# A change to a kernel

A Trainium2 kernel in raw Bass. Each change is traced through the code before it is run; then its result is given, and at the end why.

## The inputs

The reference program's inputs, by name, type and shape:

~~~text
L0_attn_input_embeddings: float32 [8, 256, 128]
L0_attn_token_ids: int32 [2, 256]
L0_attn_w_qkv: float32 [384, 128]
L0_attn_b_qkv: float32 [384]
L0_attn_w_out: float32 [128, 128]
L0_attn_b_out: float32 [128]
L0_ffn_fc1_A: float32 [32, 128, 64]
L0_ffn_fc1_B: float32 [32, 64, 512]
L0_ffn_fc2_A: float32 [32, 512, 64]
L0_ffn_fc2_B: float32 [32, 64, 128]
L0_ffn_fc1_logits: float32 [32]
L0_ffn_fc2_logits: float32 [32]
~~~

## The kernel

This version passes the check below.

~~~python
from contextlib import ExitStack
import concourse.bass as bass
from concourse import mybir
F32 = mybir.dt.float32
BF16 = mybir.dt.bfloat16
ALU = mybir.AluOpType
ACT = mybir.ActivationFunctionType
AX = mybir.AxisListType
P = 128
B, S, D = 8, 256, 128
H, HD = 16, 8
WIN = 16
HALO = WIN // 2
QB = 32
KW = QB + WIN
NQ = 4
BLOCKS = S // QB
HALF = BLOCKS // 2
NWIN = BLOCKS + 1
XW = NWIN * QB
TILES = S // P
F = 512
FI = F // P
NP, R = 32, 64
CH = NP * R // P
KK = P // R
GT = 4
GROUPS = B * TILES // GT
EPS = 1e-5
SCALE = float(HD) ** -0.5
def block_kernel(nc, x, xt, w_qk_t, w_v_t, b_qkv, w_out_t, b_out, a1_t, b1, a2_t, b2, lg1, lg2, eye, band, qmask, out):
    x_v = x.rearrange("b (t p) d -> p (b t) d", p=P)
    out_v = out.rearrange("b (t p) d -> p (b t) d", p=P)
    a1_v = a1_t.rearrange("(c p) d -> p c d", p=P)
    b1_v = b1.rearrange("(c p) f -> p c f", p=P)
    a2_v = a2_t.rearrange("(c p) f -> p c f", p=P)
    b2_v = b2.rearrange("(c p) o -> p c o", p=P)
    with ExitStack() as ctx:
        def sb(name, shape, dt=F32):
            return ctx.enter_context(nc.sbuf_tensor(name, shape, dt))
        def sem(name):
            return ctx.enter_context(nc.semaphore(name))
        ident = sb("ident", [P, P])
        ident_bf = sb("ident_bf", [P, P], BF16)
        band_f = sb("band_f", [P, 3, KW])
        band_bf = sb("band_bf", [P, 3, NQ, KW], BF16)
        qm = sb("qm", [P, NQ])
        wqkT = sb("wqkT", [P, 2, D])
        wvT = sb("wvT", [P, NQ, NQ * HD])
        woutT = sb("woutT", [P, D])
        bqkv = sb("bqkv", [P, 3])
        bqm = sb("bqm", [P, NQ])
        bout = sb("bout", [P, D])
        row_bias = sb("row_bias", [P, D])
        xT = sb("xT", [P, XW])
        qx = sb("qx", [P, BLOCKS, NQ, QB])
        kx = sb("kx", [P, NQ, S + WIN])
        vx = sb("vx", [P, NWIN, NQ, NQ, HD + 1])
        top = sb("top", [P, 2, HALF * NQ])
        pr = sb("pr", [P, 2, HALF * NQ, 2 * QB])
        pT = sb("pT", [P, 2, HALF, NQ, 2, QB])
        rden = sb("rden", [P, BLOCKS * NQ])
        cx = sb("cx", [P, BLOCKS, NQ * HD])
        cT = sb("cT", [P, BLOCKS, QB])
        z = sb("z", [P, TILES, D])
        stats = sb("stats", [P, TILES, 6])
        mv = sb("mv", [P, TILES, 2])
        rstd = sb("rstd", [P, TILES])
        x1 = sb("x1", [P, TILES, D])
        xr = sb("xr", [P, B * TILES, D])
        x1_all = sb("x1_all", [P, B * TILES, D])
        x1T = sb("x1T", [P, B * S])
        lg = sb("lg", [P, 2, NP])
        lmax = sb("lmax", [P, 2])
        lsh = sb("lsh", [P, 2, NP])
        lexp = sb("lexp", [P, 2, NP])
        lsum = sb("lsum", [P, 2])
        linv = sb("linv", [P, 2])
        wcol = sb("wcol", [P, 2, CH])
        a1s = sb("a1s", [P, CH, D])
        a1w = sb("a1w", [P, CH, D])
        b1s = sb("b1s", [P, CH, F])
        a2s = sb("a2s", [P, CH, F])
        b2s = sb("b2s", [P, CH, D])
        b2w = sb("b2w", [P, CH, D])
        w1 = sb("w1", [P, FI, P])
        w2 = sb("w2", [P, FI, D])
        hT = sb("hT", [P, FI, GT * P])
        zz = sb("zz", [P, GT, D])
        stats2 = sb("stats2", [P, GT, 6])
        mv2 = sb("mv2", [P, GT, 2])
        rstd2 = sb("rstd2", [P, GT])
        yo = sb("yo", [P, GT, D])
        warm = sb("warm", [P, 1])
        epsc = sb("epsc", [P, GT])
        halfc = sb("halfc", [P, GT])
        ps = ctx.enter_context(nc.psum_tensor("ps", [P, 8, 512], F32))
        def scores_ps(u):
            return ps[:, 2 * u:2 * u + 2, 0:2 * NQ * KW]
        qk_ps = ps[:, 4, :]
        x1T_ps = ps[:, 5, 0:S]
        v_ps = ps[:, 6, 0:NWIN * NQ * HD]
        cx_ps = ps[:, 7, 0:BLOCKS * NQ * (HD + 1)]
        y_ps = ps[:, 5, S:S + TILES * D]
        w1_ps = ps[:, 4, :]
        w2_ps = [ps[:, i, 0:D] for i in range(FI)]
        h_ps = [ps[:, 0, :], ps[:, 1, :], ps[:, 2, :], ps[:, 3, :]]
        ff_ps = ps[:, 6, :]
        x_loaded = sem("x_loaded")
        wqk_loaded = sem("wqk_loaded")
        wv_loaded = sem("wv_loaded")
        wout_loaded = sem("wout_loaded")
        resid_loaded = sem("resid_loaded")
        ident_loaded = sem("ident_loaded")
        band_loaded = sem("band_loaded")
        biases_loaded = sem("biases_loaded")
        logits_loaded = sem("logits_loaded")
        bout_loaded = sem("bout_loaded")
        parts_loaded = [sem(f"parts_loaded{n}") for n in range(4)]
        stored = sem("stored")
        xT_cleared = sem("xT_cleared")
        cleared = sem("cleared")
        vx_cleared = sem("vx_cleared")
        consts_made = sem("consts_made")
        warmed = sem("warmed")
        bqm_made = sem("bqm_made")
        rowb_ready = sem("rowb_ready")
        rowb_made = sem("rowb_made")
        lg_step = sem("lg_step")
        lg_exp = sem("lg_exp")
        wcol_made = sem("wcol_made")
        x_biased = sem("x_biased")
        qk_ready = sem("qk_ready")
        qk_placed = sem("qk_placed")
        v_ready = sem("v_ready")
        v_placed = sem("v_placed")
        scored = sem("scored")
        max_found = sem("max_found")
        shifted = sem("shifted")
        exp_done = sem("exp_done")
        p_turned = sem("p_turned")
        attended = sem("attended")
        den_inverted = sem("den_inverted")
        normalised = sem("normalised")
        cx_turned = sem("cx_turned")
        y_ready = sem("y_ready")
        z_added = sem("z_added")
        stats_made = sem("stats_made")
        mv_made = sem("mv_made")
        rstd_made = sem("rstd_made")
        x1_made = sem("x1_made")
        x1_kept = sem("x1_kept")
        x1_turned = sem("x1_turned")
        x1T_copied = sem("x1T_copied")
        a1_scaled = sem("a1_scaled")
        b2_scaled = sem("b2_scaled")
        w1_ready = sem("w1_ready")
        w2_ready = sem("w2_ready")
        w1_copied = sem("w1_copied")
        w2_copied = sem("w2_copied")
        h_ready = sem("h_ready")
        h_done = sem("h_done")
        ff_ready = sem("ff_ready")
        zz_made = sem("zz_made")
        stats2_made = sem("stats2_made")
        mv2_made = sem("mv2_made")
        rstd2_made = sem("rstd2_made")
        yo_made = sem("yo_made")
        block = ctx.enter_context(nc.Block())
        def over_batches(eng, batch):
            batch(0, first=True)
            batch(1)
            with eng.Fori(2, B - 1) as b:
                batch(b)
            batch(B - 1, last=True)
        @block.sync
        def _(sp):
            sp.dma_start(wqkT[:, :, :], w_qk_t.rearrange("d (n m) -> d n m", n=2)).then_inc(wqk_loaded, 16)
            sp.wait_ge(xT_cleared, 1)
            sp.dma_start(xT[:, HALO:HALO + S], xt[:, 0, :]).then_inc(x_loaded, 16)
            sp.dma_start(wvT[:, :, :], w_v_t.rearrange("d (u e) -> d u e", u=NQ)).then_inc(wv_loaded, 16)
            sp.dma_start(band_f[:, :, :], band).then_inc(band_loaded, 16)
            sp.dma_start(woutT[:, :], w_out_t).then_inc(wout_loaded, 16)
            sp.dma_start(xr[:, :, :], x_v).then_inc(resid_loaded, 16)
            def batch(b, first=False, last=False):
                if not last:
                    sp.wait_ge(v_ready, b + 1)
                    sp.dma_start(xT[:, HALO:HALO + S], xt[:, bass.ds(b + 1, 1), :].rearrange("d a s -> d (a s)"))\
                      .then_inc(x_loaded, 16)
                cs = bass.ds(b * (CH // B), CH // B)
                if not first:
                    for n in range(4):
                        sp.wait_ge(parts_loaded[n], 16 * b)
                sp.dma_start(a1s[:, cs, :], a1_v[:, cs, :]).then_inc(parts_loaded[0], 16)
                sp.dma_start(b1s[:, cs, :], b1_v[:, cs, :]).then_inc(parts_loaded[1], 16)
                sp.dma_start(a2s[:, cs, :], a2_v[:, cs, :]).then_inc(parts_loaded[2], 16)
                sp.dma_start(b2s[:, cs, :], b2_v[:, cs, :]).then_inc(parts_loaded[3], 16)
            over_batches(sp, batch)
            with sp.Fori(0, GROUPS) as g:
                sp.wait_ge(yo_made, GT * (g + 1))
                sp.dma_start(out_v[:, bass.ds(g * GT, GT), :], yo[:, :, :]).then_inc(stored, 16)
            sp.wait_ge(stored, 16 * GROUPS)
        @block.tensor
        def _(pe):
            def project(b):
                pe.wait_ge(x_loaded, 16 * (b + 1))
                for n in range(2):
                    mm = pe.matmul(qk_ps[:, n * S:(n + 1) * S], wqkT[:, n, :], xT[:, HALO:HALO + S],
                                   start=True, stop=True)
                mm.then_inc(qk_ready, 1)
            def values(b):
                if not (isinstance(b, int) and b == 0):
                    pe.wait_ge(v_placed, NQ * b)
                for m in range(NWIN):
                    for u in range(NQ):
                        mm = pe.matmul(v_ps[QB * u:QB * (u + 1), m * NQ * HD:(m + 1) * NQ * HD],
                                       xT[:, m * QB:(m + 1) * QB], wvT[:, u, :], start=True, stop=True)
                mm.then_inc(v_ready, 1)
            def scores(b):
                pe.wait_ge(qk_placed, 8 * (b + 1))
                for u in range(2):
                    for n in range(HALF):
                        m = u * HALF + n
                        o = scores_ps(u)[:, n // 2, (n % 2) * NQ * KW:(n % 2 + 1) * NQ * KW]
                        kind = 0 if m == 0 else 2 if m == BLOCKS - 1 else 1
                        pe.matmul(o, qx[:, m, :, :], kx[:, :, m * QB:m * QB + KW],
                                  start=True, stop=False)
                        mm = pe.matmul(o, ident_bf[:, :], band_bf[:, kind, :, :], start=False, stop=True)
                        if n % 2 == 1:
                            mm.then_inc(scored, 1)
            def attend(b):
                pe.wait_ge(v_placed, 4 * (b + 1))
                for u in range(2):
                    for n in range(HALF):
                        if n == 0:
                            pe.wait_ge(p_turned, 3 * b + u + 1)
                        if u == 1 and n == 2:
                            pe.wait_ge(p_turned, 3 * b + 3)
                        m = u * HALF + n
                        for j in range(NQ):
                            o = cx_ps[QB * j:QB * (j + 1), m * NQ * (HD + 1):(m + 1) * NQ * (HD + 1)]
                            for w in range(2):
                                mm = pe.matmul(o, pT[:, u, n, j, w, :], vx[:, m + w, j, :, :],
                                               start=(w == 0), stop=(w == 1))
                mm.then_inc(attended, 1)
            def project_out(b):
                if not (isinstance(b, int) and b == 0):
                    pe.wait_ge(x1T_copied, b)
                pe.wait_ge(cx_turned, b + 1)
                for t in range(TILES):
                    mm = pe.matmul(y_ps[:, t * D:(t + 1) * D], cT[:, t * HALF:(t + 1) * HALF, :],
                                   woutT[:, :], start=True, stop=True)
                mm.then_inc(y_ready, 1)
            def turn_x1(b):
                pe.wait_ge(x1_made, 2 * b + 2)
                for t in range(TILES):
                    mm = pe.transpose(x1T_ps[:, t * P:(t + 1) * P], x1[:, t, :], ident[:, :])
                mm.then_inc(x1_turned, 1)
            pe.wait_ge(wqk_loaded, 16)
            project(0)
            pe.wait_ge(wv_loaded, 16)
            values(0)
            pe.wait_ge(biases_loaded, 32)
            pe.wait_ge(wout_loaded, 16)
            pe.matmul(ps[:, 0, 0:D], bqkv[:, 2:3].broadcast_to([P, P]), woutT[:, :],
                      start=True, stop=True).then_inc(rowb_ready, 1)
            pe.wait_ge(ident_loaded, 16)
            pe.wait_ge(consts_made, 2)
            pe.wait_ge(cleared, 3)
            pe.wait_ge(rowb_made, 1)
            def batch(b, first=False, last=False):
                scores(b)
                if not (isinstance(b, int) and b < 2):
                    turn_x1(b - 2)
                if not last:
                    project(b + 1)
                if not first:
                    project_out(b - 1)
                if not last:
                    values(b + 1)
                attend(b)
            over_batches(pe, batch)
            turn_x1(B - 2)
            for n in range(2):
                pe.wait_ge(parts_loaded[n], 16 * B)
            pe.wait_ge(a1_scaled, B)
            for c in range(CH):
                mm = pe.matmul(w1_ps, a1w[:, c, :], b1s[:, c, :], start=(c == 0), stop=(c == CH - 1))
            mm.then_inc(w1_ready, 1)
            project_out(B - 1)
            pe.wait_ge(parts_loaded[2], 16 * B)
            pe.wait_ge(b2_scaled, B)
            for i in range(FI):
                for c in range(CH):
                    mm = pe.matmul(w2_ps[i], a2s[:, c, i * P:(i + 1) * P], b2w[:, c, :],
                                   start=(c == 0), stop=(c == CH - 1))
                mm.then_inc(w2_ready, 1)
                if i == FI // 2 - 1:
                    turn_x1(B - 1)
            pe.wait_ge(w1_copied, 1)
            def ff_out(g, i):
                pe.wait_ge(h_done, FI * g + i + 1)
                for t in range(GT):
                    mm = pe.matmul(ff_ps[:, t * D:(t + 1) * D], hT[:, i, t * P:(t + 1) * P], w2[:, i, :],
                                   start=(i == 0 and t == 0), stop=(i == FI - 1), skip_group_check=True)
                return mm
            def group(g, first=False):
                for i in range(FI):
                    if first:
                        pe.wait_ge(w2_copied, i + 1)
                    pe.matmul(h_ps[i], w1[:, i, :], x1T[:, bass.ds(g * GT * P, GT * P)],
                              start=True, stop=True).then_inc(h_ready, 1)
                    if i == 1 and first:
                        pe.wait_ge(w2_copied, FI)
                    if i == 1 and not first:
                        pe.wait_ge(zz_made, g)
                    if i >= 1:
                        ff_out(g, i - 1)
                ff_out(g, FI - 1).then_inc(ff_ready, 1)
            group(0, first=True)
            pe.wait_ge(x1T_copied, B)
            with pe.Fori(1, GROUPS) as g:
                group(g)
        @block.scalar
        def _(act):
            act.dma_start(bqkv[:, :], b_qkv).then_inc(biases_loaded, 16)
            act.dma_start(qm[:, :], qmask).then_inc(biases_loaded, 16)
            act.wait_ge(xT_cleared, 1)
            act.activation(warm[:, :], xT[:, 0:1], ACT.Exp).then_inc(warmed, 1)
            act.dma_start(ident[:, :], eye).then_inc(ident_loaded, 16)
            act.dma_start(bout[:, :], b_out.rearrange("(a n) -> a n", a=1).broadcast_to([P, D]))\
               .then_inc(bout_loaded, 16)
            act.dma_start(lg[:, 0, :], lg1.rearrange("(a n) -> a n", a=1).broadcast_to([P, NP]))\
               .then_inc(logits_loaded, 16)
            act.dma_start(lg[:, 1, :], lg2.rearrange("(a n) -> a n", a=1).broadcast_to([P, NP]))\
               .then_inc(logits_loaded, 16)
            def place_qk(b):
                act.wait_ge(qk_ready, b + 1)
                for u in range(NQ):
                    act.activation(qx[:, :, u, :], qk_ps[:, 0:S].rearrange("p (m q) -> p m q", q=QB), ACT.Identity, bias=bqm[:, u:u + 1],
                                   scale=qm[:, u:u + 1]).then_inc(qk_placed, 1)
                for j in range(NQ):
                    r = slice(QB * j, QB * (j + 1))
                    act.activation(kx[r, j, HALO:HALO + S], qk_ps[r, S:2 * S], ACT.Identity,
                                   bias=bqkv[r, 1:2]).then_inc(qk_placed, 1)
            def place_v(b):
                act.wait_ge(v_ready, b + 1)
                for u in range(NQ):
                    r = slice(QB * u, QB * (u + 1))
                    act.activation(vx[r, :, :, u, 0:HD],
                                   v_ps[r, :].rearrange("p (m j d) -> p m j d", m=NWIN, j=NQ),
                                   ACT.Copy).then_inc(v_placed, 1)
            def exponentials(b, u):
                act.wait_ge(shifted, 2 * b + u + 1)
                act.activation(pr[:, u, :, 0:KW], pr[:, u, :, 0:KW], ACT.Exp).then_inc(exp_done, 1)
            def copy_x1T(b):
                act.wait_ge(x1_turned, b + 1)
                act.activation(x1T[:, bass.ds(b * S, S)], x1T_ps, ACT.Copy).then_inc(x1T_copied, 1)
            act.wait_ge(cleared, 3)
            act.wait_ge(bqm_made, 1)
            place_qk(0)
            act.wait_ge(vx_cleared, 5)
            place_v(0)
            act.wait_ge(lg_step, 2)
            act.activation(lexp[:, :, :], lsh[:, :, :], ACT.Exp).then_inc(lg_exp, 1)
            def batch(b, first=False, last=False):
                exponentials(b, 0)
                if not (isinstance(b, int) and b < 2):
                    copy_x1T(b - 2)
                exponentials(b, 1)
                if not last:
                    place_qk(b + 1)
                    act.wait_ge(attended, b + 1)
                    place_v(b + 1)
            over_batches(act, batch)
            copy_x1T(B - 2)
            for i in range(FI):
                act.wait_ge(w2_ready, i + 1)
                act.activation(w2[:, i, :], w2_ps[i], ACT.Copy).then_inc(w2_copied, 1)
                if i == FI // 2 - 1:
                    copy_x1T(B - 1)
            def gelu(g, first=False):
                for i in range(FI):
                    act.wait_ge(h_ready, FI * g + i + 1)
                    if i == 0 and not first:
                        act.wait_ge(ff_ready, g)
                    act.activation(hT[:, i, :], h_ps[i], ACT.Gelu_apprx_tanh).then_inc(h_done, 1)
            gelu(0, first=True)
            with act.Fori(1, GROUPS) as g:
                gelu(g)
        @block.vector
        def _(dve):
            dve.memset(xT[:, :], 0.0).then_inc(xT_cleared, 1)
            dve.memset(kx[:, :, :], 0.0).then_inc(cleared, 1)
            dve.memset(pr[:, 0, :, KW:], 0.0).then_inc(cleared, 1)
            dve.memset(pr[:, 1, :, KW:], 0.0).then_inc(cleared, 1)
            dve.wait_ge(vx_cleared, 1)
            for u in range(NQ):
                dve.memset(vx[QB * u:QB * (u + 1), :, :, u, HD], 1.0).then_inc(vx_cleared, 1)
            dve.wait_ge(biases_loaded, 32)
            dve.tensor_scalar(bqm[:, :], qm[:, :], bqkv[:, 0:1], None, ALU.mult).then_inc(bqm_made, 1)
            dve.wait_ge(band_loaded, 16)
            dve.tensor_copy(band_bf[:, :, :, :], band_f[:, :, :].unsqueeze(2).broadcast_to([P, 3, NQ, KW]))\
               .then_inc(consts_made, 1)
            dve.wait_ge(ident_loaded, 16)
            dve.tensor_copy(ident_bf[:, :], ident[:, :]).then_inc(consts_made, 1)
            dve.wait_ge(bout_loaded, 16)
            dve.wait_ge(rowb_ready, 1)
            dve.tensor_tensor(row_bias[:, :], ps[:, 0, 0:D], bout[:, :], ALU.add).then_inc(rowb_made, 1)
            def shift(b, u):
                s4 = scores_ps(u).rearrange("p c (g k) -> p c g k", k=KW)
                t3 = top[:, u, :].rearrange("p (c g) -> p c g", c=2)
                for c in range(2):
                    dve.wait_ge(scored, 4 * b + 2 * u + c + 1)
                    dve.tensor_reduce(t3[:, c, :], s4[:, c, :, :], AX.X, ALU.max).then_inc(max_found, 1)
                dve.wait_ge(max_found, 4 * b + 2 * u + 2)
                dve.tensor_tensor(pr[:, u, :, 0:KW].rearrange("p (c g) k -> p c g k", c=2), s4,
                                  t3.unsqueeze(3).broadcast_to([P, 2, HALF * NQ // 2, KW]),
                                  ALU.subtract).then_inc(shifted, 1)
            def add_residual(b):
                dve.wait_ge(y_ready, b + 1)
                dve.wait_ge(x_biased, b + 1)
                if not (isinstance(b, int) and b == 0):
                    dve.wait_ge(x1_made, 2 * b)
                dve.tensor_tensor(z[:, :, :], y_ps.rearrange("p (t d) -> p t d", t=TILES),
                                  xr[:, bass.ds(b * TILES, TILES), :], ALU.add).then_inc(z_added, 1)
                dve.wait_ge(z_added, b + 1)
                for t in range(TILES):
                    dve.bn_stats(stats[:, t, :], z[:, t, :]).then_inc(stats_made, 1)
            def moments(b):
                for t in range(TILES):
                    dve.bn_aggr(mv[:, t, :], stats[:, t, :]).then_inc(mv_made, 1)
            def turn_p(b, u, blocks=slice(0, HALF)):
                g = slice(blocks.start * NQ, blocks.stop * NQ)
                dve.wait_ge(exp_done, 2 * b + u + 1)
                dve.transpose(pT[:, u, blocks, :, :, :].rearrange("p n j w q -> p (n j w q)"),
                              pr[:, u, g, :].rearrange("p g k -> p (g k)")).then_inc(p_turned, 1)
            def normalise(b):
                c3 = cx_ps.rearrange("p (g e) -> p g e", e=HD + 1)
                dve.wait_ge(attended, b + 1)
                dve.reciprocal(rden[:, :], c3[:, :, HD]).then_inc(den_inverted, 1)
                dve.wait_ge(den_inverted, b + 1)
                dve.tensor_tensor(cx[:, :, :].rearrange("p m (u d) -> p (m u) d", u=NQ), c3[:, :, 0:HD],
                                  rden[:, :].unsqueeze(2).broadcast_to([P, BLOCKS * NQ, HD]),
                                  ALU.mult).then_inc(normalised, 1)
                dve.wait_ge(normalised, b + 1)
                dve.transpose(cT[:, :, :].rearrange("p m q -> p (m q)"),
                              cx[:, :, :].rearrange("p m e -> p (m e)")).then_inc(cx_turned, 1)
            def batch(b, first=False, last=False):
                shift(b, 0)
                shift(b, 1)
                turn_p(b, 0)
                turn_p(b, 1, slice(0, HALF // 2))
                if not first:
                    add_residual(b - 1)
                    dve.wait_ge(stats_made, TILES * b)
                turn_p(b, 1, slice(HALF // 2, HALF))
                if not first:
                    moments(b - 1)
                normalise(b)
            dve.wait_ge(logits_loaded, 32)
            dve.tensor_reduce(lmax[:, :], lg[:, :, :], AX.X, ALU.max).then_inc(lg_step, 1)
            dve.wait_ge(lg_step, 1)
            dve.tensor_tensor(lsh[:, :, :], lg[:, :, :], lmax[:, :].unsqueeze(2).broadcast_to([P, 2, NP]),
                              ALU.subtract).then_inc(lg_step, 1)
            dve.wait_ge(lg_exp, 1)
            dve.tensor_reduce(lsum[:, :], lexp[:, :, :], AX.X, ALU.add).then_inc(lg_step, 1)
            dve.wait_ge(lg_step, 3)
            dve.reciprocal(linv[:, :], lsum[:, :]).then_inc(lg_step, 1)
            dve.wait_ge(lg_step, 4)
            for k in range(KK):
                r = slice(R * k, R * (k + 1))
                for n in range(2):
                    dve.tensor_scalar(wcol[r, n, :], lexp[r, n, k::KK], linv[r, n:n + 1], None,
                                      ALU.mult).then_inc(wcol_made, 1)
            over_batches(dve, batch)
            dve.wait_ge(w1_ready, 1)
            dve.tensor_copy(w1[:, :, :], w1_ps.rearrange("p (i q) -> p i q", i=FI)).then_inc(w1_copied, 1)
            add_residual(B - 1)
            dve.wait_ge(stats_made, TILES * B)
            moments(B - 1)
            def finish(g, first=False):
                dve.wait_ge(ff_ready, g + 1)
                if first:
                    dve.wait_ge(x1_kept, B)
                else:
                    dve.wait_ge(yo_made, GT * g)
                dve.tensor_tensor(zz[:, :, :], ff_ps.rearrange("p (t d) -> p t d", t=GT),
                                  x1_all[:, bass.ds(g * GT, GT), :], ALU.add).then_inc(zz_made, 1)
                dve.wait_ge(zz_made, g + 1)
                for t in range(GT):
                    dve.bn_stats(stats2[:, t, :], zz[:, t, :]).then_inc(stats2_made, 1)
                dve.wait_ge(stats2_made, GT * (g + 1))
                for t in range(GT):
                    dve.bn_aggr(mv2[:, t, :], stats2[:, t, :]).then_inc(mv2_made, 1)
                if not first:
                    dve.wait_ge(stored, 16 * g)
                dve.wait_ge(rstd2_made, 2 * g + 2)
                for t in range(GT):
                    dve.tensor_scalar(yo[:, t, :], zz[:, t, :], mv2[:, t, 0:1], rstd2[:, t:t + 1],
                                      ALU.subtract, ALU.mult).then_inc(yo_made, 1)
            for g in range(GROUPS):
                finish(g, first=(g == 0))
        @block.gpsimd
        def _(pool):
            pool.memset(vx[:, :, :, :, :], 0.0).then_inc(vx_cleared, 1)
            pool.memset(epsc[:, :], EPS).then_inc(rstd_made, 1)
            pool.memset(halfc[:, :], -0.5).then_inc(rstd_made, 1)
            pool.wait_ge(rowb_made, 1)
            pool.wait_ge(resid_loaded, 16)
            def bias_x(b):
                xb = xr[:, bass.ds(b * TILES, TILES), :]
                pool.tensor_tensor(xb, xb,
                                   row_bias[:, :].unsqueeze(1).broadcast_to([P, TILES, D]),
                                   ALU.add).then_inc(x_biased, 1)
            def scale_parts(b):
                cs = bass.ds(b * (CH // B), CH // B)
                pool.wait_ge(parts_loaded[0], 16 * (b + 1))
                pool.wait_ge(parts_loaded[3], 16 * (b + 1))
                pool.tensor_tensor(a1w[:, cs, :], a1s[:, cs, :],
                                   wcol[:, 0, cs].unsqueeze(2).broadcast_to([P, CH // B, D]),
                                   ALU.mult).then_inc(a1_scaled, 1)
                pool.tensor_tensor(b2w[:, cs, :], b2s[:, cs, :],
                                   wcol[:, 1, cs].unsqueeze(2).broadcast_to([P, CH // B, D]),
                                   ALU.mult).then_inc(b2_scaled, 1)
            def normalise_z(b, first=False):
                pool.wait_ge(mv_made, TILES * (b + 1))
                pool.tensor_tensor(rstd[:, :], mv[:, :, 1], epsc[:, 0:TILES], ALU.add).then_inc(rstd_made, 1)
                pool.wait_ge(rstd_made, 2 * b + 3)
                pool.tensor_tensor(rstd[:, :], rstd[:, :], halfc[:, 0:TILES], ALU.pow).then_inc(rstd_made, 1)
                pool.wait_ge(rstd_made, 2 * b + 4)
                if not first:
                    pool.wait_ge(x1_turned, b)
                    pool.wait_ge(x1_kept, b)
                pool.tensor_tensor(x1[:, :, :], z[:, :, :], mv[:, :, 0:1].broadcast_to([P, TILES, D]),
                                   ALU.subtract).then_inc(x1_made, 1)
                pool.wait_ge(x1_made, 2 * b + 1)
                pool.tensor_tensor(x1[:, :, :], x1[:, :, :], rstd[:, :].unsqueeze(2).broadcast_to([P, TILES, D]),
                                   ALU.mult).then_inc(x1_made, 1)
                pool.wait_ge(x1_made, 2 * b + 2)
                pool.tensor_copy(x1_all[:, bass.ds(b * TILES, TILES), :], x1[:, :, :]).then_inc(x1_kept, 1)
            bias_x(0)
            bias_x(1)
            pool.wait_ge(wcol_made, 4)
            scale_parts(0)
            normalise_z(0, first=True)
            with pool.Fori(1, B - 1) as b:
                bias_x(b + 1)
                scale_parts(b)
                normalise_z(b)
            scale_parts(B - 1)
            normalise_z(B - 1)
            with pool.Fori(0, GROUPS) as g:
                pool.wait_ge(mv2_made, GT * (g + 1))
                pool.tensor_tensor(rstd2[:, :], mv2[:, :, 1], epsc[:, :], ALU.add).then_inc(rstd2_made, 1)
                pool.wait_ge(rstd2_made, 2 * g + 1)
                pool.tensor_tensor(rstd2[:, :], rstd2[:, :], halfc[:, :], ALU.pow).then_inc(rstd2_made, 1)
def shape_constants():
    import numpy as np
    eye = np.eye(P, dtype=np.float32)
    r = np.arange(P)[:, None] % QB
    w = np.arange(KW)[None, :]
    band = np.stack([(w >= r) & (w <= r + WIN) & (w >= HALO),
                     (w >= r) & (w <= r + WIN),
                     (w >= r) & (w <= r + WIN) & (w < KW - HALO)], axis=1)
    band = np.where(band, 0.0, -1e30).astype(np.float32)
    qmask = ((np.arange(P)[:, None] // HD) % NQ == np.arange(NQ)[None, :]) * SCALE
    return eye, band, qmask.astype(np.float32)
def kernel(**inputs):
    import numpy as np
    import concourse.bacc as bacc
    from concourse.bass_utils import run_bass_kernel_spmd
    eye, band, qmask = shape_constants()
    x = np.asarray(inputs["L0_attn_input_embeddings"])
    w_qkv = np.asarray(inputs["L0_attn_w_qkv"])
    rows = {
        "x": x,
        "x_t": x.transpose(2, 0, 1),
        "w_qk_t": w_qkv[:2 * D].T,
        "w_v_t": w_qkv[2 * D:].T.reshape(D, NQ, NQ, HD).transpose(0, 2, 1, 3).reshape(D, D),
        "b_qkv": np.asarray(inputs["L0_attn_b_qkv"]).reshape(3, D).T,
        "w_out_t": np.asarray(inputs["L0_attn_w_out"]).T,
        "b_out": np.asarray(inputs["L0_attn_b_out"]),
        "fc1_a_t": np.asarray(inputs["L0_ffn_fc1_A"]).transpose(0, 2, 1).reshape(NP * R, D),
        "fc1_b": np.asarray(inputs["L0_ffn_fc1_B"]).reshape(NP * R, F),
        "fc2_a_t": np.asarray(inputs["L0_ffn_fc2_A"]).transpose(0, 2, 1).reshape(NP * R, F),
        "fc2_b": np.asarray(inputs["L0_ffn_fc2_B"]).reshape(NP * R, D),
        "fc1_logits": np.asarray(inputs["L0_ffn_fc1_logits"]),
        "fc2_logits": np.asarray(inputs["L0_ffn_fc2_logits"]),
    }
    arrays = {"in_" + n: np.ascontiguousarray(a) for n, a in rows.items()}
    arrays.update(c_eye=eye, c_band=band, c_qmask=qmask)
    nc = bacc.Bacc("TRN2", target_bir_lowering=False, num_devices=1)
    args = [nc.dram_tensor(n, a.shape, F32, kind="ExternalInput").ap() for n, a in arrays.items()]
    out = nc.dram_tensor("out", (B, S, D), F32, kind="ExternalOutput").ap()
    block_kernel(nc, *args, out)
    r = run_bass_kernel_spmd(nc, [arrays], core_ids=[0])
    return r.results[0]["out"]
~~~

## The check

Each version is built for the chip and then run in the instruction-level simulator with its race detector on. The run must end, and the outputs must be finite and agree with the reference within bounds. A version can fail by a data race, a semaphore race, a deadlock, NaN or inf, wrong values, a read of memory that it has not written, or a refusal by the build. The simulator fills memory that was never written with NaN and refuses most reads of bytes that still belong to an earlier tile.

## Change 1, to the kernel above

~~~diff
--- before.py
+++ after.py
@@ -23,18 +23,18 @@
 FI = F // P
 NP, R = 32, 64
 CH = NP * R // P
+CB = 2 * CH // B
+MID = CH // CB
 KK = P // R
 GT = 4
 GROUPS = B * TILES // GT
 EPS = 1e-5
 SCALE = float(HD) ** -0.5
-def block_kernel(nc, x, xt, w_qk_t, w_v_t, b_qkv, w_out_t, b_out, a1_t, b1, a2_t, b2, lg1, lg2, eye, band, qmask, out):
+def block_kernel(nc, x, xt, w_qk_t, w_v_t, b_qkv, w_out_t, b_out, narrow, wide, lg1, lg2, eye, band, qmask, out):
     x_v = x.rearrange("b (t p) d -> p (b t) d", p=P)
     out_v = out.rearrange("b (t p) d -> p (b t) d", p=P)
-    a1_v = a1_t.rearrange("(c p) d -> p c d", p=P)
-    b1_v = b1.rearrange("(c p) f -> p c f", p=P)
-    a2_v = a2_t.rearrange("(c p) f -> p c f", p=P)
-    b2_v = b2.rearrange("(c p) o -> p c o", p=P)
+    narrow_v = narrow.rearrange("(c p) d -> p c d", p=P)
+    wide_v = wide.rearrange("(c p) f -> p c f", p=P)
     with ExitStack() as ctx:
         def sb(name, shape, dt=F32):
             return ctx.enter_context(nc.sbuf_tensor(name, shape, dt))
@@ -76,14 +76,12 @@
         lexp = sb("lexp", [P, 2, NP])
         lsum = sb("lsum", [P, 2])
         linv = sb("linv", [P, 2])
-        wcol = sb("wcol", [P, 2, CH])
-        a1s = sb("a1s", [P, CH, D])
-        a1w = sb("a1w", [P, CH, D])
-        b1s = sb("b1s", [P, CH, F])
-        a2s = sb("a2s", [P, CH, F])
-        b2s = sb("b2s", [P, CH, D])
-        b2w = sb("b2w", [P, CH, D])
+        wcol = sb("wcol", [P, 2 * CH])
+        nar = sb("nar", [P, 2 * CH, D])
+        narw = sb("narw", [P, CB, D])
+        wid = sb("wid", [P, 2 * CH, F])
         w1 = sb("w1", [P, FI, P])
+        w2t = sb("w2t", [P, F])
         w2 = sb("w2", [P, FI, D])
         hT = sb("hT", [P, FI, GT * P])
         zz = sb("zz", [P, GT, D])
@@ -98,12 +96,12 @@
         def scores_ps(u):
             return ps[:, 2 * u:2 * u + 2, 0:2 * NQ * KW]
         qk_ps = ps[:, 4, :]
-        x1T_ps = ps[:, 5, 0:S]
+        yt_ps = ps[:, 5, 0:S]
         v_ps = ps[:, 6, 0:NWIN * NQ * HD]
-        cx_ps = ps[:, 7, 0:BLOCKS * NQ * (HD + 1)]
-        y_ps = ps[:, 5, S:S + TILES * D]
-        w1_ps = ps[:, 4, :]
-        w2_ps = [ps[:, i, 0:D] for i in range(FI)]
+        C0 = NWIN * NQ * HD
+        cx_ps = ps[:, 5:7, C0:C0 + HALF * NQ * (HD + 1)]
+        w_ps = ps[:, 7, :]
+        w2_ps = ps[:, 4, :]
         h_ps = [ps[:, 0, :], ps[:, 1, :], ps[:, 2, :], ps[:, 3, :]]
         ff_ps = ps[:, 6, :]
         x_loaded = sem("x_loaded")
@@ -116,7 +114,7 @@
         biases_loaded = sem("biases_loaded")
         logits_loaded = sem("logits_loaded")
         bout_loaded = sem("bout_loaded")
-        parts_loaded = [sem(f"parts_loaded{n}") for n in range(4)]
+        parts_loaded = [sem(f"parts_loaded{n}") for n in range(2)]
         stored = sem("stored")
         xT_cleared = sem("xT_cleared")
         cleared = sem("cleared")
@@ -152,11 +150,11 @@
         x1_kept = sem("x1_kept")
         x1_turned = sem("x1_turned")
         x1T_copied = sem("x1T_copied")
-        a1_scaled = sem("a1_scaled")
-        b2_scaled = sem("b2_scaled")
-        w1_ready = sem("w1_ready")
+        narrow_scaled = sem("narrow_scaled")
+        composed = sem("composed")
+        w1_copied = sem("w1_copied")
+        w2t_copied = sem("w2t_copied")
         w2_ready = sem("w2_ready")
-        w1_copied = sem("w1_copied")
         w2_copied = sem("w2_copied")
         h_ready = sem("h_ready")
         h_done = sem("h_done")
@@ -170,7 +168,10 @@
         def over_batches(eng, batch):
             batch(0, first=True)
             batch(1)
-            with eng.Fori(2, B - 1) as b:
+            with eng.Fori(2, MID) as b:
+                batch(b)
+            batch(MID, mid=True)
+            with eng.Fori(MID + 1, B - 1) as b:
                 batch(b)
             batch(B - 1, last=True)
         @block.sync
@@ -181,20 +182,21 @@
             sp.dma_start(wvT[:, :, :], w_v_t.rearrange("d (u e) -> d u e", u=NQ)).then_inc(wv_loaded, 16)
             sp.dma_start(band_f[:, :, :], band).then_inc(band_loaded, 16)
             sp.dma_start(woutT[:, :], w_out_t).then_inc(wout_loaded, 16)
+            def load_parts(b):
+                cs = bass.ds(b * CB, CB)
+                if not (isinstance(b, int) and b == 0):
+                    for n in range(2):
+                        sp.wait_ge(parts_loaded[n], 16 * b)
+                sp.dma_start(nar[:, cs, :], narrow_v[:, cs, :]).then_inc(parts_loaded[0], 16)
+                sp.dma_start(wid[:, cs, :], wide_v[:, cs, :]).then_inc(parts_loaded[1], 16)
+            load_parts(0)
             sp.dma_start(xr[:, :, :], x_v).then_inc(resid_loaded, 16)
-            def batch(b, first=False, last=False):
+            def batch(b, first=False, mid=False, last=False):
                 if not last:
                     sp.wait_ge(v_ready, b + 1)
                     sp.dma_start(xT[:, HALO:HALO + S], xt[:, bass.ds(b + 1, 1), :].rearrange("d a s -> d (a s)"))\
                       .then_inc(x_loaded, 16)
-                cs = bass.ds(b * (CH // B), CH // B)
-                if not first:
-                    for n in range(4):
-                        sp.wait_ge(parts_loaded[n], 16 * b)
-                sp.dma_start(a1s[:, cs, :], a1_v[:, cs, :]).then_inc(parts_loaded[0], 16)
-                sp.dma_start(b1s[:, cs, :], b1_v[:, cs, :]).then_inc(parts_loaded[1], 16)
-                sp.dma_start(a2s[:, cs, :], a2_v[:, cs, :]).then_inc(parts_loaded[2], 16)
-                sp.dma_start(b2s[:, cs, :], b2_v[:, cs, :]).then_inc(parts_loaded[3], 16)
+                    load_parts(b + 1)
             over_batches(sp, batch)
             with sp.Fori(0, GROUPS) as g:
                 sp.wait_ge(yo_made, GT * (g + 1))
@@ -230,6 +232,8 @@
                             mm.then_inc(scored, 1)
             def attend(b):
                 pe.wait_ge(v_placed, 4 * (b + 1))
+                if not (isinstance(b, int) and b == 0):
+                    pe.wait_ge(z_added, b)
                 for u in range(2):
                     for n in range(HALF):
                         if n == 0:
@@ -238,7 +242,7 @@
                             pe.wait_ge(p_turned, 3 * b + 3)
                         m = u * HALF + n
                         for j in range(NQ):
-                            o = cx_ps[QB * j:QB * (j + 1), m * NQ * (HD + 1):(m + 1) * NQ * (HD + 1)]
+                            o = cx_ps[QB * j:QB * (j + 1), u, n * NQ * (HD + 1):(n + 1) * NQ * (HD + 1)]
                             for w in range(2):
                                 mm = pe.matmul(o, pT[:, u, n, j, w, :], vx[:, m + w, j, :, :],
                                                start=(w == 0), stop=(w == 1))
@@ -248,14 +252,22 @@
                     pe.wait_ge(x1T_copied, b)
                 pe.wait_ge(cx_turned, b + 1)
                 for t in range(TILES):
-                    mm = pe.matmul(y_ps[:, t * D:(t + 1) * D], cT[:, t * HALF:(t + 1) * HALF, :],
+                    mm = pe.matmul(yt_ps[:, t * D:(t + 1) * D], cT[:, t * HALF:(t + 1) * HALF, :],
                                    woutT[:, :], start=True, stop=True)
                 mm.then_inc(y_ready, 1)
             def turn_x1(b):
                 pe.wait_ge(x1_made, 2 * b + 2)
                 for t in range(TILES):
-                    mm = pe.transpose(x1T_ps[:, t * P:(t + 1) * P], x1[:, t, :], ident[:, :])
+                    mm = pe.transpose(yt_ps[:, t * P:(t + 1) * P], x1[:, t, :], ident[:, :])
                 mm.then_inc(x1_turned, 1)
+            def compose(b, start=False, stop=False):
+                pe.wait_ge(parts_loaded[1], 16 * (b + 1))
+                pe.wait_ge(narrow_scaled, b + 1)
+                for c in range(CB):
+                    mm = pe.matmul(w_ps, narw[:, c, :],
+                                   wid[:, bass.ds(b * CB + c, 1), :].rearrange("p a f -> p (a f)"),
+                                   start=(start and c == 0), stop=(stop and c == CB - 1), skip_group_check=True)
+                mm.then_inc(composed, 1)
             pe.wait_ge(wqk_loaded, 16)
             project(0)
             pe.wait_ge(wv_loaded, 16)
@@ -268,12 +280,15 @@
             pe.wait_ge(consts_made, 2)
             pe.wait_ge(cleared, 3)
             pe.wait_ge(rowb_made, 1)
-            def batch(b, first=False, last=False):
+            def batch(b, first=False, mid=False, last=False):
                 scores(b)
                 if not (isinstance(b, int) and b < 2):
                     turn_x1(b - 2)
                 if not last:
                     project(b + 1)
+                if mid:
+                    pe.wait_ge(w1_copied, 1)
+                compose(b, start=(first or mid), stop=last)
                 if not first:
                     project_out(b - 1)
                 if not last:
@@ -281,45 +296,39 @@
                 attend(b)
             over_batches(pe, batch)
             turn_x1(B - 2)
-            for n in range(2):
-                pe.wait_ge(parts_loaded[n], 16 * B)
-            pe.wait_ge(a1_scaled, B)
-            for c in range(CH):
-                mm = pe.matmul(w1_ps, a1w[:, c, :], b1s[:, c, :], start=(c == 0), stop=(c == CH - 1))
-            mm.then_inc(w1_ready, 1)
-            project_out(B - 1)
-            pe.wait_ge(parts_loaded[2], 16 * B)
-            pe.wait_ge(b2_scaled, B)
+            pe.wait_ge(w2t_copied, 1)
             for i in range(FI):
-                for c in range(CH):
-                    mm = pe.matmul(w2_ps[i], a2s[:, c, i * P:(i + 1) * P], b2w[:, c, :],
-                                   start=(c == 0), stop=(c == CH - 1))
-                mm.then_inc(w2_ready, 1)
-                if i == FI // 2 - 1:
-                    turn_x1(B - 1)
-            pe.wait_ge(w1_copied, 1)
+                mm = pe.transpose(w2_ps[:, i * D:(i + 1) * D], w2t[:, i * P:(i + 1) * P], ident[:, :])
+            mm.then_inc(w2_ready, 1)
+            def ff_in(g, i):
+                pe.matmul(h_ps[i], w1[:, i, :], x1T[:, bass.ds(g * GT * P, GT * P)],
+                          start=True, stop=True).then_inc(h_ready, 1)
             def ff_out(g, i):
                 pe.wait_ge(h_done, FI * g + i + 1)
                 for t in range(GT):
                     mm = pe.matmul(ff_ps[:, t * D:(t + 1) * D], hT[:, i, t * P:(t + 1) * P], w2[:, i, :],
                                    start=(i == 0 and t == 0), stop=(i == FI - 1), skip_group_check=True)
                 return mm
-            def group(g, first=False):
+            for i in range(FI):
+                ff_in(0, i)
+            project_out(B - 1)
+            pe.wait_ge(w2_copied, 1)
+            for i in range(FI):
+                mm = ff_out(0, i)
+            mm.then_inc(ff_ready, 1)
+            def group(g, second=False):
                 for i in range(FI):
-                    if first:
-                        pe.wait_ge(w2_copied, i + 1)
-                    pe.matmul(h_ps[i], w1[:, i, :], x1T[:, bass.ds(g * GT * P, GT * P)],
-                              start=True, stop=True).then_inc(h_ready, 1)
-                    if i == 1 and first:
-                        pe.wait_ge(w2_copied, FI)
-                    if i == 1 and not first:
+                    ff_in(g, i)
+                    if i == 1:
                         pe.wait_ge(zz_made, g)
                     if i >= 1:
                         ff_out(g, i - 1)
+                if second:
+                    turn_x1(B - 1)
                 ff_out(g, FI - 1).then_inc(ff_ready, 1)
-            group(0, first=True)
+            group(1, second=True)
             pe.wait_ge(x1T_copied, B)
-            with pe.Fori(1, GROUPS) as g:
+            with pe.Fori(2, GROUPS) as g:
                 group(g)
         @block.scalar
         def _(act):
@@ -355,7 +364,7 @@
                 act.activation(pr[:, u, :, 0:KW], pr[:, u, :, 0:KW], ACT.Exp).then_inc(exp_done, 1)
             def copy_x1T(b):
                 act.wait_ge(x1_turned, b + 1)
-                act.activation(x1T[:, bass.ds(b * S, S)], x1T_ps, ACT.Copy).then_inc(x1T_copied, 1)
+                act.activation(x1T[:, bass.ds(b * S, S)], yt_ps, ACT.Copy).then_inc(x1T_copied, 1)
             act.wait_ge(cleared, 3)
             act.wait_ge(bqm_made, 1)
             place_qk(0)
@@ -363,7 +372,10 @@
             place_v(0)
             act.wait_ge(lg_step, 2)
             act.activation(lexp[:, :, :], lsh[:, :, :], ACT.Exp).then_inc(lg_exp, 1)
-            def batch(b, first=False, last=False):
+            def batch(b, first=False, mid=False, last=False):
+                if mid:
+                    act.wait_ge(composed, MID)
+                    act.activation(w1[:, :, :].rearrange("p i q -> p (i q)"), w_ps, ACT.Copy).then_inc(w1_copied, 1)
                 exponentials(b, 0)
                 if not (isinstance(b, int) and b < 2):
                     copy_x1T(b - 2)
@@ -373,12 +385,11 @@
                     act.wait_ge(attended, b + 1)
                     place_v(b + 1)
             over_batches(act, batch)
+            act.wait_ge(composed, B)
+            act.activation(w2t[:, :], w_ps, ACT.Copy).then_inc(w2t_copied, 1)
             copy_x1T(B - 2)
-            for i in range(FI):
-                act.wait_ge(w2_ready, i + 1)
-                act.activation(w2[:, i, :], w2_ps[i], ACT.Copy).then_inc(w2_copied, 1)
-                if i == FI // 2 - 1:
-                    copy_x1T(B - 1)
+            act.wait_ge(w2_ready, 1)
+            act.activation(w2[:, :, :].rearrange("p i d -> p (i d)"), w2_ps, ACT.Copy).then_inc(w2_copied, 1)
             def gelu(g, first=False):
                 for i in range(FI):
                     act.wait_ge(h_ready, FI * g + i + 1)
@@ -386,7 +397,9 @@
                         act.wait_ge(ff_ready, g)
                     act.activation(hT[:, i, :], h_ps[i], ACT.Gelu_apprx_tanh).then_inc(h_done, 1)
             gelu(0, first=True)
-            with act.Fori(1, GROUPS) as g:
+            gelu(1)
+            copy_x1T(B - 1)
+            with act.Fori(2, GROUPS) as g:
                 gelu(g)
         @block.vector
         def _(dve):
@@ -422,7 +435,7 @@
                 dve.wait_ge(x_biased, b + 1)
                 if not (isinstance(b, int) and b == 0):
                     dve.wait_ge(x1_made, 2 * b)
-                dve.tensor_tensor(z[:, :, :], y_ps.rearrange("p (t d) -> p t d", t=TILES),
+                dve.tensor_tensor(z[:, :, :], yt_ps.rearrange("p (t d) -> p t d", t=TILES),
                                   xr[:, bass.ds(b * TILES, TILES), :], ALU.add).then_inc(z_added, 1)
                 dve.wait_ge(z_added, b + 1)
                 for t in range(TILES):
@@ -436,17 +449,18 @@
                 dve.transpose(pT[:, u, blocks, :, :, :].rearrange("p n j w q -> p (n j w q)"),
                               pr[:, u, g, :].rearrange("p g k -> p (g k)")).then_inc(p_turned, 1)
             def normalise(b):
-                c3 = cx_ps.rearrange("p (g e) -> p g e", e=HD + 1)
+                c3 = cx_ps.rearrange("p a (g e) -> p a g e", e=HD + 1)
                 dve.wait_ge(attended, b + 1)
-                dve.reciprocal(rden[:, :], c3[:, :, HD]).then_inc(den_inverted, 1)
+                dve.reciprocal(rden[:, :].rearrange("p (a g) -> p a g", a=2), c3[:, :, :, HD]).then_inc(den_inverted, 1)
                 dve.wait_ge(den_inverted, b + 1)
-                dve.tensor_tensor(cx[:, :, :].rearrange("p m (u d) -> p (m u) d", u=NQ), c3[:, :, 0:HD],
-                                  rden[:, :].unsqueeze(2).broadcast_to([P, BLOCKS * NQ, HD]),
+                dve.tensor_tensor(cx[:, :, :].rearrange("p (a m) (u d) -> p a (m u) d", a=2, u=NQ), c3[:, :, :, 0:HD],
+                                  rden[:, :].rearrange("p (a g) -> p a g", a=2).unsqueeze(3)
+                                  .broadcast_to([P, 2, HALF * NQ, HD]),
                                   ALU.mult).then_inc(normalised, 1)
                 dve.wait_ge(normalised, b + 1)
                 dve.transpose(cT[:, :, :].rearrange("p m q -> p (m q)"),
                               cx[:, :, :].rearrange("p m e -> p (m e)")).then_inc(cx_turned, 1)
-            def batch(b, first=False, last=False):
+            def batch(b, first=False, mid=False, last=False):
                 shift(b, 0)
                 shift(b, 1)
                 turn_p(b, 0)
@@ -471,11 +485,9 @@
             for k in range(KK):
                 r = slice(R * k, R * (k + 1))
                 for n in range(2):
-                    dve.tensor_scalar(wcol[r, n, :], lexp[r, n, k::KK], linv[r, n:n + 1], None,
+                    dve.tensor_scalar(wcol[r, n * CH:(n + 1) * CH], lexp[r, n, k::KK], linv[r, n:n + 1], None,
                                       ALU.mult).then_inc(wcol_made, 1)
             over_batches(dve, batch)
-            dve.wait_ge(w1_ready, 1)
-            dve.tensor_copy(w1[:, :, :], w1_ps.rearrange("p (i q) -> p i q", i=FI)).then_inc(w1_copied, 1)
             add_residual(B - 1)
             dve.wait_ge(stats_made, TILES * B)
             moments(B - 1)
@@ -514,15 +526,13 @@
                                    row_bias[:, :].unsqueeze(1).broadcast_to([P, TILES, D]),
                                    ALU.add).then_inc(x_biased, 1)
             def scale_parts(b):
-                cs = bass.ds(b * (CH // B), CH // B)
                 pool.wait_ge(parts_loaded[0], 16 * (b + 1))
-                pool.wait_ge(parts_loaded[3], 16 * (b + 1))
-                pool.tensor_tensor(a1w[:, cs, :], a1s[:, cs, :],
-                                   wcol[:, 0, cs].unsqueeze(2).broadcast_to([P, CH // B, D]),
-                                   ALU.mult).then_inc(a1_scaled, 1)
-                pool.tensor_tensor(b2w[:, cs, :], b2s[:, cs, :],
-                                   wcol[:, 1, cs].unsqueeze(2).broadcast_to([P, CH // B, D]),
-                                   ALU.mult).then_inc(b2_scaled, 1)
+                if not (isinstance(b, int) and b == 0):
+                    pool.wait_ge(composed, b)
+                cs = bass.ds(b * CB, CB)
+                pool.tensor_tensor(narw[:, :, :], nar[:, cs, :],
+                                   wcol[:, cs].unsqueeze(2).broadcast_to([P, CB, D]),
+                                   ALU.mult).then_inc(narrow_scaled, 1)
             def normalise_z(b, first=False):
                 pool.wait_ge(mv_made, TILES * (b + 1))
                 pool.tensor_tensor(rstd[:, :], mv[:, :, 1], epsc[:, 0:TILES], ALU.add).then_inc(rstd_made, 1)
@@ -581,10 +591,10 @@
         "b_qkv": np.asarray(inputs["L0_attn_b_qkv"]).reshape(3, D).T,
         "w_out_t": np.asarray(inputs["L0_attn_w_out"]).T,
         "b_out": np.asarray(inputs["L0_attn_b_out"]),
-        "fc1_a_t": np.asarray(inputs["L0_ffn_fc1_A"]).transpose(0, 2, 1).reshape(NP * R, D),
-        "fc1_b": np.asarray(inputs["L0_ffn_fc1_B"]).reshape(NP * R, F),
-        "fc2_a_t": np.asarray(inputs["L0_ffn_fc2_A"]).transpose(0, 2, 1).reshape(NP * R, F),
-        "fc2_b": np.asarray(inputs["L0_ffn_fc2_B"]).reshape(NP * R, D),
+        "narrow": np.concatenate([np.asarray(inputs["L0_ffn_fc1_A"]).transpose(0, 2, 1).reshape(NP * R, D),
+                                  np.asarray(inputs["L0_ffn_fc2_B"]).reshape(NP * R, D)]),
+        "wide": np.concatenate([np.asarray(inputs["L0_ffn_fc1_B"]).reshape(NP * R, F),
+                                np.asarray(inputs["L0_ffn_fc2_A"]).transpose(0, 2, 1).reshape(NP * R, F)]),
         "fc1_logits": np.asarray(inputs["L0_ffn_fc1_logits"]),
         "fc2_logits": np.asarray(inputs["L0_ffn_fc2_logits"]),
     }
~~~

### Trace

1. Hunks in order.
- Constants: CB = 2*16/8 = 4; MID is settled in step 2. The four factor inputs become `narrow` and `wide`.
- SBUF: `nar`, `narw` (one slot of CB chunks), `wid`, `w2t` and a flat `wcol` replace the six factor buffers.
- PSUM: `yt_ps` is bank 5, columns 0:256. `cx_ps` is banks 5 and 6 from column 288. `w_ps` is bank 7 and `w2_ps` is bank 4.
- Semaphores: two `parts_loaded`, plus `narrow_scaled`, `composed` and `w2t_copied`.
- `over_batches` gains a `mid` trip. SP gets `load_parts`.
- PE: `attend` waits on `z_added`. `compose(b)` goes between `project(b + 1)` and `project_out(b - 1)`. The tail is reordered.
- ACT: copies `w_ps` to `w1` at mid and to `w2t` at the end. `copy_x1T(B - 1)` moves after `gelu(1)`.
- DVE: `add_residual` and `normalise` take the new views, `wcol` is written flat, and the `w1` copy is gone.
- Pool: `scale_parts` writes `narw` and waits on `composed`. Its call sites are not in the diff.
- Host: the factors are concatenated.

2. Shapes. CH = 32*64/128 = 16, so CB = 4 and MID = 16/4 = 4. The chunks number 32, and eight batches of four cover them. Batches 0..3 are fc1 and 4..7 are fc2. The loops run b = 2..3, then 4, then 5..6, then 7, so each batch runs once. `wcol` columns 0:16 and 16:32 match the order in `narrow`. The sums are fc1 A^T B, giving [D, F], and fc2 B2^T A2, giving [D, F]. The latter is transposed in 128-column pieces into `w2[:, i, :]`, which has the orientation that `ff_out` uses.

3. SP. `load_parts(0)` fills slice 0. `load_parts(b + 1)` runs in batches 0..6 after `v_ready >= b + 1`, and waits for `parts_loaded[n] >= 16*(b + 1)` first. Each increment is therefore separated from the next. The slices are distinct, so nothing is overwritten. `v_ready` 1 comes from the PE prologue, so SP starts freely.

4. SBUF space. `nar` is 16 KiB and `wid` 64 KiB, the same as `a1s`+`b2s` and `b1s`+`a2s`. `narw` is 2 KiB where `a1w` and `b2w` took 16 KiB, and `w2t` adds 2 KiB. The total shrinks.

5. Accumulation in bank 7. `start` is set at b = 0, c = 0 and again at b = 4, c = 0. Only `w_ps` lives in that bank, so no other start clears its bits. Before the b = 4 start, PE waits for `w1_copied`. ACT makes that copy after `composed >= 4`. The flags and that handoff are consistent, provided the trips are reached.

6. Can `compose(b)` always get its `narw`? PE waits `narrow_scaled >= b + 1`.
- b = 0: Pool runs `bias_x(0)`, `bias_x(1)`, waits `wcol_made >= 4`, then `scale_parts(0)`. That needs `parts_loaded[0] >= 16` and raises `narrow_scaled` to 1. The `wcol` chain on DVE needs `lg_exp`, which ACT issues after `place_v(0)`, before any batch. `compose(0)` passes, and `composed` = 1. `values(1)` and `attend(0)` follow.
- b = 1: PE does `scores(1)` and `project(2)`, skips `turn_x1`, then enters `compose(1)` and needs `narrow_scaled >= 2`. The second increment is `scale_parts(1)`. Where is it in Pool's stream?

7. Pool's printed order is `scale_parts(0)`, `normalise_z(0, first=True)`, then the loop whose first trip is `bias_x(2)`, `scale_parts(1)`, `normalise_z(1)`. So `normalise_z(0)` must get through first. It begins with `pool.wait_ge(mv_made, TILES * (b + 1))`, that is `mv_made >= 2`.

8. Who raises `mv_made`? Only `moments`. `moments(0)` sits in DVE `batch(1)`, under `if not first`, after `add_residual(0)`. That starts with `dve.wait_ge(y_ready, b + 1)`, that is `y_ready >= 1`.

9. Who raises `y_ready`? Only `project_out`. DVE `batch(0)` raises neither semaphore, and PE `batch(0)` skips `project_out` because `first` is true. `project_out(0)` is in PE `batch(1)`, after `compose(b, ...)` in that same function. PE executes its waits in program order, so it does not reach `project_out(0)` while blocked in `compose(1)`.

10. The cycle is closed:
- PE `compose(1)` needs `narrow_scaled` 2, from Pool `scale_parts(1)`.
- Pool is stopped in `normalise_z(0)` on `mv_made` 2, from DVE `moments(0)`.
- DVE is stopped in `add_residual(0)` on `y_ready` 1, from PE `project_out(0)`.
- PE `project_out(0)` stands behind `compose(1)`.

No second producer exists for any of the three counts. In the earlier version PE used the scaled parts only after all batches, so Pool's order did no harm. The diff leaves Pool's call sites alone.

11. Banks 5 and 6 before that point. In batch 0 `attend(0)` writes both. `attended` = 1 then releases DVE `normalise(0)`, which reads bank 6 at columns 288:432, and also ACT `place_v(1)`, which reads bank 6 at columns 0:288 in every quadrant. Nothing orders these two reads. The Trainium skill's PSUM page says that two engines on one bank and quadrant collide, reads against reads included. No bytes are written in either read of PSUM, so whether the race detector counts this pair is not settled by the code.

12. Later trips. In batch b, `turn_x1(b - 2)` writes bank 5. Its gates are `x1_made >= 2b - 2` and, through `scores(b)`, `qk_placed`. Neither depends on DVE `normalise(b - 1)`, which reads bank 5 at 288:432. That is a PE write beside a DVE read in one bank, with nothing between them. Its first instance is `turn_x1(0)` in batch 2, beyond the point where PE stops. `values(b + 1)` is safe against `normalise(b - 1)` through `cx_turned` in `project_out(b - 1)`, and `attend(b)` is safe against the residual read through `z_added >= b`.

13. Operands. `w_ps` is one bank, and the [P, 512] ACT reads and the [128, 128] fp32 transposes into bank 4 are legal. Pool touches only SBUF. The two-bank `cx_ps` reads by DVE have matching shapes, [P, 2, 16] in the reciprocal and [P, 2, 16, 8] in the `tensor_tensor`. Nothing here points to a build refusal.

14. Weighing. The wait cycle of step 10 holds on every schedule and stops batch 1. The read pair of step 11 is reached earlier, but counts only if unordered reads of one bank are reported. The write against read of step 12 is never reached. The forecast is a hang with PE in `compose(1)`, Pool in `normalise_z(0)` and DVE in `add_residual(0)`. A bank conflict report is the lesser possibility.

Verdict before the run: it deadlocks (chance of passing: 2 in 100).

### Result

The version failed with a data race.

~~~text
PsumBankConflict: PSUM bank conflict (core 0): Activation READ(ps) and the earlier DVE READ(ps) both use PSUM bank 6, partitions 0-31, and nothing orders them: the earlier instruction is DVE instruction #30 and engine Activation is only synchronized with DVE instructions through #29.
Prior Instruction I-1561 : DVE Reciprocal wait:S[attended]>=1 out=[dt.float32@rden_set:[[32, 128], [1, 32]]] in=[dt.float32@ps_set+2856:[[4096, 128], [512, 2], [9, 16]]]  update:S[den_inverted]++1
Current Instruction I-1310 : ACT Activation wait:S[v_ready]>=2 out=[dt.float32@vx_set:[[1296, 32], [36, 36], [1, 8]]] in=[dt.float32@ps_set+3072:[[4096, 32], [1, 288]], 0, 1, 0] func=ActivationFunctionType.Copy  update:S[v_placed]++1
~~~

## Trying a fix

Step 11 found it: I-1561, the `rden` reciprocal of `normalise(0)`, and I-1310, `place_v(1)`, both read bank 6. ACT must wait for `normalised`. Step 12 gives the bank 5 sibling, cured by `cx_turned` before both turns; step 10's cycle needs Pool to scale one batch ahead.

~~~diff
--- before.py
+++ after.py
@@ -284,4 +284,5 @@
                 scores(b)
                 if not (isinstance(b, int) and b < 2):
+                    pe.wait_ge(cx_turned, b)
                     turn_x1(b - 2)
                 if not last:
@@ -296,4 +297,5 @@
                 attend(b)
             over_batches(pe, batch)
+            pe.wait_ge(cx_turned, B)
             turn_x1(B - 2)
             pe.wait_ge(w2t_copied, 1)
@@ -383,5 +385,5 @@
                 if not last:
                     place_qk(b + 1)
-                    act.wait_ge(attended, b + 1)
+                    act.wait_ge(normalised, b + 1)
                     place_v(b + 1)
             over_batches(act, batch)
@@ -554,10 +556,10 @@
             pool.wait_ge(wcol_made, 4)
             scale_parts(0)
+            scale_parts(1)
             normalise_z(0, first=True)
             with pool.Fori(1, B - 1) as b:
                 bias_x(b + 1)
-                scale_parts(b)
+                scale_parts(b + 1)
                 normalise_z(b)
-            scale_parts(B - 1)
             normalise_z(B - 1)
             with pool.Fori(0, GROUPS) as g:
~~~

`normalised` covers both DVE reads and, through DVE's own wait, `attended`. Each new `cx_turned` count comes from a batch whose `attend` PE has already issued, so neither wait can close a cycle. `scale_parts(b + 1)` waits only for `compose(b)`, which precedes every count that `normalise_z(b)` needs; each slice is still scaled once. The remaining risk is ACT's read of bank 7 at `mid`, whose group has no `stop`. A pass is likely. Chance of passing: 85 in 100.

The patched version passed the check.

The run confirms a cure; no chip ran it. No hunk was tested alone. ACT's `place_v(b + 1)` no longer overlaps the two PSUM reads of `normalise(b)`, and `cx_turned` also waits for a transpose outside PSUM. "ACT must wait for `normalised`" is too strict: `cx_turned` would serve. Nor is Pool's order "needs": `compose(b)` after `project_out(b - 1)` would break that cycle. "waits only for `compose(b)`" omits `parts_loaded[0]`.

## Why change 1 failed

The deciding rule is in the message and on the Trainium skill's PSUM page: two engines on one bank and quadrant collide, reads against reads included. Before the change `cx_ps` was alone in bank 7, so `attended` sufficed for `place_v` and `turn_x1` needed no wait on `normalise`.

The cycle's rule is that an engine passes its waits in program order, so a count must not depend on work behind the wait for it. Before, PE used the scaled parts only after all batches.

A chip would be harmed where the accesses overlap: the page measures ScalarE reads against VectorE reads as error 1004, with wrong data in most colliding reads.

The trace in hindsight. Step 11 found the exact pair but left it open: "whether the race detector counts this pair is not settled by the code". Step 14 then ranked it behind the hang. The check lists data races, and the PSUM rule that step 11 itself cited covers read against read. The pair is reached in batch 0, the cycle only in batch 1, so the race had to come first.

The cycle of steps 6 to 10 holds in the printed code, but the failing run stopped before it. The patched version removes it by calling `scale_parts(1)` before `normalise_z(0, first=True)` and `scale_parts(b + 1)` in the loop. Step 12's bank 5 conflict, also never reached, is closed by the waits on `cx_turned` before `turn_x1(b - 2)` and `turn_x1(B - 2)`. Step 5's handoff of bank 7 and the counts of step 2, MID = 4 and CB = 4, hold.

To carry over. When a change moves a PSUM region into a bank that another buffer uses, list every pair of engines on that bank and quadrant, reads against reads included, and find the semaphore that orders each pair. Rank the faults found by the batch in which each is reached.
